# A change to a kernel

A Trainium2 kernel in Tile for eight cores. Each change is traced through the code before it is run; then its result is given, and at the end why.

## The inputs

From the reference program:

~~~python
kernel_name = 'mk_adj_preln_d2_adj_r2_1d5219'
_drawn_inputs = setup_float32
def setup_float32(seed: int=0):
    np.random.seed(seed)
    _w = jnp.asarray
    def _rec_inputs():
        import jax
        import jax.numpy as jnp
        _gk = jax.random.key(0)
        x = -0.0002928 + 1 * jax.random.normal(jax.random.fold_in(_gk, 1), (2048, 256), jnp.float32)
        _a = jax.random.bernoulli(jax.random.fold_in(_gk, 2), 0.0078125, (2048, 2048))
        _a = jnp.logical_or(_a, jnp.swapaxes(_a, -1, -2))
        _a = jnp.logical_or(_a, jnp.eye(2048, dtype=bool))
        _af = _a.astype(jnp.float32)
        _af = _af * jax.random.uniform(jax.random.fold_in(_gk, 3), (2048, 2048), jnp.float32, 0.05, 1000000000.0)
        adj = _af
        return (x, adj)
    x, adj = _rec_inputs()
    def _L0_gnn_setup():
        import jax, jax.numpy as jnp
        import numpy as np
        N_HEADS = 4
        N_HIDDEN = 256
        SLOPE = 0.01
        NEG = -1000000000.0
        key = jax.random.key(0)
        k1, k2, k3, k4 = jax.random.split(key, 4)
        N, F_IN = (4096, 256)
        h = jax.random.normal(k1, (N, F_IN), dtype=jnp.float32)
        W = jax.random.normal(k2, (F_IN, N_HIDDEN * N_HEADS), dtype=jnp.float32) * 0.05
        a = jax.random.normal(k3, (N_HEADS, 2 * N_HIDDEN, 1), dtype=jnp.float32) * 0.05
        adj_mat = jnp.where(jax.random.uniform(k4, (N, N)) < 0.01, 0.0, NEG).astype(jnp.float32)
        return {'h': h, 'adj_mat': adj_mat, 'W': W, 'a': a}
    _L0_gnn_all = _L0_gnn_setup()
    _L0_gnn_in = {k: v for k, v in _L0_gnn_all.items() if k in ('W', 'a')}
    del _L0_gnn_all
    def _L1_gnn_setup():
        import jax, jax.numpy as jnp
        import numpy as np
        N = 4096
        F_IN = 256
        F_OUT = 256
        DENSITY = 0.01
        key = jax.random.key(0)
        k_x, k_adj, k_w, k_b = jax.random.split(key, 4)
        input_features = jax.random.normal(k_x, (N, F_IN), dtype=jnp.float32)
        adj = (jax.random.uniform(k_adj, (N, N)) < DENSITY).astype(jnp.float32)
        idx = jnp.arange(N)
        adj = adj.at[idx, idx].set(1.0)
        W = jax.random.normal(k_w, (F_IN, F_OUT), dtype=jnp.float32) / np.sqrt(F_IN)
        b = jax.random.normal(k_b, (F_OUT,), dtype=jnp.float32) * 0.01
        return {'input_features': input_features, 'adj': adj, 'W': W, 'b': b}
    _L1_gnn_all = _L1_gnn_setup()
    _L1_gnn_in = {k: v for k, v in _L1_gnn_all.items() if k in ('W', 'b')}
    del _L1_gnn_all
    return {'x': x, 'adj': adj, 'L0_gnn_W': _L0_gnn_in['W'], 'L0_gnn_a': _L0_gnn_in['a'], 'L1_gnn_W': _L1_gnn_in['W'], 'L1_gnn_b': _L1_gnn_in['b']}
def setup_float32(seed=0):
    import zlib
    import numpy as np
    out = dict(_drawn_inputs(seed))
    spreads = {}
    factors = {'L1_gnn_b': 6.897}
    for name, (base, spread) in spreads.items():
        noise = np.random.default_rng([zlib.crc32(name.encode()), seed]).standard_normal(out[name].shape)
        drawn = base * np.exp(spread * noise) if base else spread * noise
        out[name] = jnp.asarray(drawn.astype(out[name].dtype))
    for name, factor in factors.items():
        out[name] = (out[name] * factor).astype(out[name].dtype)
    return out
def setup_inputs():
    return {k: jnp.asarray(v).astype(jnp.bfloat16) for k, v in setup_float32(0).items()}
~~~

## The kernel

This version passes the check below.

~~~python
import concourse.bass as bass
import concourse.tile as tile
from concourse import mybir
from concourse.libnrt import PhysicalAddress
from concourse.replica_groups import get_dma_mask_from_physical, logical_to_physical_core_id
BF = mybir.dt.bfloat16
F16 = mybir.dt.float16
F32 = mybir.dt.float32
I32 = mybir.dt.int32
ALU = mybir.AluOpType
ACT = mybir.ActivationFunctionType
AX = mybir.AxisListType
GROUPS = [list(range(8))]
N = 2048
F = 256
H = 4
NT = 16
FO = F + 1
VSQ_SAFE = (43.0 / 16.2) ** 2
KINDS = "ABAAAAABBBAAAABAABCCACACBBCCABBA"
ORDER = {
    "dve": (
        "u0 u3 u4 u14 u7 p3 u15 p0 u11 u6 p11 u12 p4 u10 p15 u5 p10 u17 p5 u9 u1 u16 p6 M0 u2 u8 p12 p2"
        " u22 u13 p16 p13 p18 u24 p22 u20 M2 R u28 u25 X p23 p19 M3 p21 u30 p20 u31 p26 u29 p31 p27 E I p28 M1"
    ),
    "act": "K W0 W1 S1 c18 c19 c21 c23 E c26 c27 I",
    "pe": (
        "a0 H0 H1 V a3 a4 a11 a10 a5 a7 a14 a6 a15 a9 a12 a2 a1 a13 a8 a16"
        " a17 a18 a22 a23 a19 a21 a20 a24 a25 I"
    ),
}
LAST = (26, 31, 30, 27, 29, 28)
SENDS = (3, 4, 6, 7)
def input_shard_spec():
    core = ("core_a", "core_b", "hbm")
    return {"x": (core, None), "adj": (core, None)}
def rank_route(arm, src_rank, dst_rank):
    base = arm.logical - arm.logical % 8
    node = arm.node_id_4
    src = PhysicalAddress.from_phys(logical_to_physical_core_id(base + src_rank, node))
    dst = PhysicalAddress.from_phys(logical_to_physical_core_id(base + dst_rank, node))
    return dst.pnc, dst.rid, get_dma_mask_from_physical(src.phys, dst.phys)
def kernel(tc, ins, outs):
    nc = tc.nc
    x, adj, W, a = ins["x"], ins["adj"], ins["L0_gnn_W"], ins["L0_gnn_a"]
    W1, b1 = ins["L1_gnn_W"], ins["L1_gnn_b"]
    out = outs[0]
    with tc.sbuf_pool(name="sb", bufs=1) as sb, tc.psum_pool(name="ps", bufs=1) as ps, tc.sbuf_pool(
        name="wk", bufs=4
    ) as wk:
        def bank(tag, shape, dt=F32, nm="pw"):
            return ps.tile(shape, dt, tag=tag, name=nm)
        xt = sb.tile([128, 2, F], BF, name="xt")
        nc.sync.dma_start(out=xt[:], in_=x[:, :].rearrange("(p t) f -> p t f", t=2))
        Wt = sb.tile([128, 2, H * F], BF, name="Wt")
        for ft in range(2):
            nc.sync.dma_start(out=Wt[:, ft, :], in_=W[ft * 128 : (ft + 1) * 128, :])
        a16 = sb.tile([16, 128], BF, name="a16")
        nc.sync.dma_start(out=a16[:], in_=a[:, :, :].flatten().rearrange("(r p) -> r p", p=128))
        adjall = sb.tile([128, 2, N], BF, name="adjall")
        adjt = [[adjall[:, t, c * 1024 : (c + 1) * 1024] for c in range(2)] for t in range(2)]
        adjr = adj[:, :].rearrange("(p t) j -> p t j", t=2)
        for t, lo, hi in ((0, 0, 1024), (0, 1024, 2048), (1, 0, 1024), (1, 1024, 1536), (1, 1536, 2048)):
            nc.sync.dma_start(out=adjall[:, t, lo:hi], in_=adjr[:, t, lo:hi])
        W1t = sb.tile([128, 2, F], BF, name="W1t")
        nc.sync.dma_start(out=W1t[:], in_=W1[:, :].rearrange("(t p) f -> p t f", p=128))
        b1t = sb.tile([128, F], BF, name="b1t")
        nc.sync.dma_start(out=b1t[:], in_=b1[:].unsqueeze(0).to_broadcast([128, F]))
        core = nc.sync.partition_id()
        def j_tile(k):
            return 2 * (k % 8) + k // 8
        def adj_block(src, t, jt):
            r = jt // 2
            s = (r % 4) * 256 + jt % 2
            return src[t][r // 4][:, s : s + 255 : 2]
        nc.scalar.preload_act_table_set("natural_log_exp_and_others")
        identt = sb.tile([128, 128], BF, name="identt")
        nc.gpsimd.memset(identt[:], 0.0)
        nc.gpsimd.affine_select(
            out=identt[:], in_=identt[:], compare_op=ALU.not_equal, fill=1.0,
            base=0, pattern=[[-1, 128]], channel_multiplier=1,
        )
        ident = identt[:]
        ones = sb.tile([128, 256], BF, name="ones")
        nc.vector.memset(ones[:], 1.0)
        hone = ones[:, 0:1]
        epst = sb.tile([128, 1], F32, name="epst")
        nc.vector.memset(epst[:], 1e-5)
        mine = sb.tile([128, 2, F], BF, name="mine")
        every2 = [sb.tile([128, 8, F], BF, name=f"res{t}") for t in range(2)]
        for t in range(2):
            nc.gpsimd.memset(every2[t][:], 0.0)
        def warmup(n):
            w_ = bank("y0", [128, 256], nm="warm")
            for _ in range(n):
                nc.tensor.matmul(w_[:], lhsT=ones[:, 0:128], rhs=ones[:], start=True, stop=True)
        def ln_a(s, nm):
            st = wk.tile([128, 6], F32, tag="bnst", name="bnst")
            nc.vector.bn_stats(st[:], s)
            mv = sb.tile([128, 2], F32, name=nm + "mv")
            nc.vector.bn_aggr(mv[:], st[:])
            return mv
        def ln_b(mv, nm):
            lnv = wk.tile([128, 1], F32, tag="lnv", name="lnv")
            nc.scalar.activation(lnv[:], mv[:, 1:2], ACT.Ln, bias=epst[:])
            rstd = sb.tile([128, 1], F32, name=nm + "rstd")
            nc.scalar.activation(rstd[:], lnv[:], ACT.Exp, scale=-0.5)
            return rstd
        def ln_relu_dve(d, s, mv, rstd):
            z = wk.tile([128, F], BF, tag="lnz", name="lnz")
            nc.vector.tensor_scalar(z[:], s, mv[:, 0:1], rstd[:], op0=ALU.subtract, op1=ALU.mult)
            nc.vector.tensor_scalar(d, z[:], 0.0, None, op0=ALU.max)
        def ln_nmr(mv, rstd, nm):
            nmr = sb.tile([128, 1], F32, name=nm + "nmr")
            nc.vector.scalar_tensor_tensor(
                nmr[:], in0=mv[:, 0:1], scalar=-1.0, in1=rstd[:], op0=ALU.mult, op1=ALU.mult
            )
            return nmr
        def ln_relu_act(d, s, rstd, nmr):
            nc.scalar.activation(d, s, ACT.Relu, bias=nmr[:], scale=rstd[:])
        amx = {}
        def amax_half(t, c):
            m = wk.tile([128, 512], BF, tag=f"mx{c}", bufs=2, name="mx")
            nc.vector.tensor_tensor(m[:], adjt[t][c][:, 0:512], adjt[t][c][:, 512:1024], op=ALU.max)
            amx[t, c] = m
        def amax_more(t, lo):
            m = amx[t, 0]
            nc.vector.tensor_tensor(m[:], m[:], adjt[t][1][:, lo : lo + 512], op=ALU.max)
        diag = sb.tile([128, 2, 128], BF, name="diag")
        def amax_comb(t):
            m = amx[t, 0]
            nc.vector.tensor_tensor(m[:], m[:], amx[t, 1][:], op=ALU.max)
        def amax_fold(t, w_):
            m = amx[t, 0]
            nc.vector.tensor_tensor(m[:, 0:w_], m[:, 0:w_], m[:, w_ : 2 * w_], op=ALU.max)
        am = sb.tile([128, 2], F32, name="am")
        def amax_max(t, w_):
            nc.vector.tensor_reduce(
                am[:, t : t + 1], amx[t, 0][:, 0:w_], axis=AX.X, op=ALU.max, negate=True
            )
        def amax_diag(t):
            nc.vector.tensor_scalar(diag[:, t, :], ident, am[:, t : t + 1], 1.0, op0=ALU.mult, op1=ALU.mult)
        def true_max_attention(sl):
            ds = bass.ds
            one = lambda nm, shape, dt=BF: sb.tile(shape, dt, name="tm_" + nm)
            zero = one("zero", [128, 128])
            nc.vector.memset(zero[:], 0.0)
            hTa = AT[:].rearrange("p (k q) i -> p k (q i)", k=2).rearrange("p k (q i) -> p k q i", i=128)
            hr = one("hr", [128, F])
            hTt = one("hTt", [128, 2, 128])
            at = one("at", [128, 16, 128])
            si = one("si", [128, 1], F32)
            hq = one("hq", [128, 2, 128])
            z = one("z", [128, 16, 128], F32)
            mx = one("mx", [128, 1], F32)
            zs = one("zs", [128, 1], F32)
            E = one("E", [128, 16, 128])
            Er = one("Er", [128, 128])
            ET = one("ET", [128, 128])
            hall = one("hall", [128, NT, F])
            adjv = adjall[:].rearrange("i t (r p u) -> i t u r p", r=8, u=2)
            zf = z[:].rearrange("i q p -> i (q p)")
            def init(k):
                nc.tensor.matmul(sl[k], lhsT=zero[:], rhs=zero[:], start=True, stop=False)
            def close(k):
                nc.tensor.matmul(sl[k], lhsT=zero[:], rhs=zero[:], start=False, stop=True)
            def turn(k, src):
                nc.tensor.matmul(sl[k], lhsT=src, rhs=ident, start=True, stop=True)
            for h in range(H):
                for u in range(2):
                    nc.vector.tensor_copy(hall[:, u * 8 : u * 8 + 8, :], every[h][u][:, :, 0:F])
                with tc.For_i(0, NT, 1) as q:
                    nc.vector.tensor_copy(hr[:], hall[:, ds(q, 1), :].rearrange("p o f -> p (o f)"))
                    for ft in range(2):
                        turn(ft, hr[:, ft * 128 : (ft + 1) * 128])
                        nc.vector.tensor_copy(hTa[:, ft, ds(q, 1), :].rearrange("f o p -> f (o p)"), sl[ft])
                with tc.For_i(0, 2, 1) as t:
                    nc.vector.tensor_copy(hr[:], hv[:, ds(t, 1), h, 0:F].rearrange("p o f -> p (o f)"))
                    for ft in range(2):
                        turn(ft, hr[:, ft * 128 : (ft + 1) * 128])
                        nc.vector.tensor_copy(hTt[:, ft], sl[ft])
                    nc.vector.tensor_copy(
                        at[:].rearrange("i (u r) p -> i u r p", u=2),
                        adjv[:, ds(t, 1)].rearrange("i o u r p -> i (o u) r p"),
                    )
                    for k in range(2):
                        nc.tensor.matmul(
                            sl[0][:, 0:1], lhsT=hTt[:, k, :], rhs=aTv[:, h, k, 0:1], start=k == 0, stop=k == 1
                        )
                    nc.vector.tensor_copy(si[:], sl[0][:, 0:1])
                    with tc.For_i(0, NT, 1) as q:
                        nc.vector.tensor_copy(hq[:], hTa[:, :, ds(q, 1), :].rearrange("f k o p -> f k (o p)"))
                        for k in range(2):
                            nc.tensor.matmul(
                                sl[0], lhsT=aTv[:, h, k, 1:2].to_broadcast([128, 128]), rhs=hq[:, k],
                                start=k == 0, stop=k == 1,
                            )
                        nc.vector.tensor_scalar(
                            z[:, ds(q, 1), :].rearrange("i o p -> i (o p)"), sl[0], si[:], None, op0=ALU.add
                        )
                    nc.vector.scalar_tensor_tensor(zf, in0=zf, scalar=0.01, in1=zf, op0=ALU.mult, op1=ALU.max)
                    nc.vector.tensor_tensor(z[:], z[:], at[:], op=ALU.add)
                    nc.vector.tensor_reduce(mx[:], zf, axis=AX.X, op=ALU.max, negate=True)
                    nc.scalar.activation(E[:].rearrange("i q p -> i (q p)"), zf, ACT.Exp, bias=mx[:], accum_out=zs[:])
                    nc.vector.tensor_scalar(zs[:], zs[:], float(H), None, op0=ALU.mult)
                    nc.vector.reciprocal(zs[:], zs[:])
                    init(1)
                    init(2)
                    with tc.For_i(0, NT, 1) as q:
                        nc.vector.tensor_copy(Er[:], E[:, ds(q, 1), :].rearrange("i o p -> i (o p)"))
                        nc.vector.tensor_copy(hr[:], hall[:, ds(q, 1), :].rearrange("p o f -> p (o f)"))
                        turn(0, Er[:])
                        nc.vector.tensor_copy(ET[:], sl[0])
                        for k in range(2):
                            nc.tensor.matmul(
                                sl[1 + k], lhsT=ET[:], rhs=hr[:, k * 128 : (k + 1) * 128], start=False, stop=False
                            )
                    for k in range(2):
                        close(1 + k)
                        acc_ = x1[:, ds(t, 1), k * 128 : (k + 1) * 128].rearrange("i o f -> i (o f)")
                        nc.vector.scalar_tensor_tensor(
                            acc_, in0=sl[1 + k], scalar=zs[:], in1=acc_, op0=ALU.mult, op1=ALU.add
                        )
        sched = tc.manual_schedule(
            engines={
                mybir.EngineType.PE, mybir.EngineType.Activation, mybir.EngineType.DVE, mybir.EngineType.Pool
            }
        )
        sched.__enter__()
        warmup(14)
        mv0 = ln_a(xt[:, 0, :], "l00")
        rs0 = ln_b(mv0, "l00")
        mv1 = ln_a(xt[:, 1, :], "l01")
        rs1 = ln_b(mv1, "l01")
        z0 = [wk.tile([128, F], BF, tag="lnz", name="lnz") for t in range(2)]
        for t, (mv, rs) in enumerate(((mv0, rs0), (mv1, rs1))):
            nc.vector.tensor_scalar(z0[t][:], xt[:, t, :], mv[:, 0:1], rs[:], op0=ALU.subtract, op1=ALU.mult)
        for t in range(2):
            nc.vector.tensor_scalar(mine[:, t, :], z0[t][:], 0.0, None, op0=ALU.max)
        WT = [sb.tile([128, 8, 128], BF, name=f"WT{ft}") for ft in range(2)]
        hT = sb.tile([128, 2, F], BF, name="hT")
        pT = bank("x0", [128, 2, F], BF)
        def w_trans(ft, half, eng_copy, tag):
            p = bank(tag, [128, 4, 128], BF)
            for c in range(4):
                lo = (half * 4 + c) * 128
                nc.tensor.transpose(p[:, c, :], Wt[:, ft, lo : lo + 128], ident)
            eng_copy(WT[ft][:, half * 4 : half * 4 + 4, :], p[:])
        w_trans(0, 0, nc.scalar.copy, "x1")
        aT = sb.tile([128, 16], BF, name="aT")
        pa = bank("y1", [128, 16], BF)
        nc.tensor.transpose(pa[:], a16[:], ident[0:16, 0:16])
        nc.vector.tensor_copy(aT[:], pa[:])
        aTv = aT[:].rearrange("p (h s t) -> p h t s", h=H, s=2, t=2)
        w_trans(0, 1, nc.vector.tensor_copy, "x2")
        w_trans(1, 0, nc.scalar.copy, "x3")
        for t in range(2):
            for dt in range(2):
                nc.tensor.transpose(
                    pT[:, dt, t * 128 : (t + 1) * 128], mine[:, t, dt * 128 : (dt + 1) * 128], ident
                )
        amax_half(0, 0)
        w_trans(1, 1, nc.scalar.copy, "y2")
        nc.scalar.copy(hT[:], pT[:])
        GT = sb.tile([128, NT, 2, 128], BF, name="GT")
        AT = sb.tile([128, NT, F], BF, name="AT")
        pG = {}
        def g_trans(t, q, tag):
            p = bank(tag, [128, 4, 128], nm="pG")
            pG[t, q] = p
            for k in range(4):
                nc.tensor.matmul(
                    p[:, k, :], lhsT=adj_block(adjt, t, j_tile(q * 4 + k)), rhs=ident, start=k == 0, stop=False
                )
        def g_max(t, q):
            nc.tensor.matmul(
                pG[t, q][:], lhsT=ones[:, 0:128], rhs=diag[:, t : t + 1, :].to_broadcast([128, 4, 128]),
                start=False, stop=True,
            )
        def g_exp(t, q):
            nc.scalar.activation(GT[:, q * 4 : q * 4 + 4, t, :], pG[t, q][:], ACT.Exp)
        pv = bank("y3", [128, 2, 2 * H])
        def vmm(ft, heads):
            for h in heads:
                for dt in range(2):
                    nc.tensor.matmul(
                        pv[:, ft, h * 2 : h * 2 + 2], lhsT=WT[ft][:, h * 2 + dt, :], rhs=aTv[:, h, dt, :],
                        start=dt == 0, stop=dt == 1,
                    )
        amax_half(0, 1)
        amax_comb(0)
        g_trans(0, 2, "y1")
        vmm(0, range(H))
        vmm(1, (0, 1))
        g_trans(0, 3, "x1")
        vmm(1, (2, 3))
        V = sb.tile([128, 2, H, 2], BF, name="V")
        nc.scalar.copy(V[:].rearrange("p t h s -> p t (h s)"), pv[:])
        ssq = sb.tile([128, 1], BF, name="ssq")
        vsq = wk.tile([128, 16], F32, tag="vsq", name="vsq")
        with nc.allow_low_precision(reason="compared with a bound that has slack"):
            nc.scalar.activation(vsq[:], pv[:].rearrange("p t c -> p (t c)"), ACT.Square, accum_out=ssq[:])
        gate = sb.tile([128, 2], F32, name="gate")
        flag = sb.tile([1, 1], I32, name="flag")
        g_trans(0, 0, "x2")
        pdq = bank("x3", [128, 2 * H + 1])
        pd = pdq[:, 0 : 2 * H].rearrange("p (t h) -> p t h", t=2)
        pq = pdq[:, 2 * H : 2 * H + 1]
        for t in range(2):
            for ft in range(2):
                nc.tensor.matmul(
                    pd[:, t, :], lhsT=hT[:, ft, t * 128 : (t + 1) * 128], rhs=V[:, ft, :, 1],
                    start=ft == 0, stop=ft == 1,
                )
        hW = {}
        def h_w(t, hp, tag):
            p = hW[t, hp] = bank(tag, [128, 2, F], nm="hW")
            for ft in range(2):
                nc.tensor.matmul(
                    p[:], lhsT=hT[:, ft, t * 128 : (t + 1) * 128], rhs=Wt[:, ft, hp * 2 * F : (hp + 1) * 2 * F],
                    start=ft == 0, stop=ft == 1,
                )
        nc.tensor.matmul(pq, lhsT=ones[:, 0:128], rhs=ssq[:], start=True, stop=True)
        amax_half(1, 0)
        amax_fold(0, 256)
        nc.vector.tensor_scalar(gate[:, 0:1], pq, VSQ_SAFE, None, op0=ALU.is_le)
        nc.vector.tensor_scalar(gate[:, 1:2], pq, VSQ_SAFE, -0.99, op0=ALU.is_le, op1=ALU.mult)
        nc.vector.tensor_scalar(flag[:], gate[0:1, 0:1], 0.5, None, op0=ALU.is_lt)
        amax_fold(0, 128)
        amax_more(1, 0)
        amax_max(0, 128)
        dmine = sb.tile([128, 2, H], F32, name="dmine")
        amax_more(1, 512)
        amax_diag(0)
        amax_max(1, 512)
        amax_diag(1)
        nc.scalar.copy(dmine[:], pd)
        vmine = sb.tile([128, 2, H], F32, name="vmine")
        nc.scalar.activation(vmine[:], pd, ACT.Exp, scale=gate[:, 0:1])
        dall = sb.tile([128, 8, 8], F32, name="dall")
        hv = sb.tile([128, 2, H, FO], BF, name="hv")
        every = [[sb.tile([128, 8, FO], BF, name=f"ev{h}{t}") for t in range(2)] for h in range(H)]
        cch = tc.collective(
            replica_groups=GROUPS, shared_outs=[dall[:]] + [e[:] for eh in every for e in eh], sems=9, stream="gh"
        )
        cc = cch.__enter__()
        arrivals, waited = [], []
        def arrived():
            for sem, inc, dst in arrivals[len(waited) :]:
                waited.append(dst)
                cc.wait_inc(sem, inc, acquire=[dst])
        def share(dst, src):
            k = len(arrivals)
            inc = cc.remote_dma_broadcast_einops(dst, src, remote_sem=cc.sems[k], repeat="R p f -> S p R f")
            arrivals.append((cc.sems[k], inc, dst))
            if k == 0:
                arrived()
        def share_h(h, t):
            if h < 2:
                nc.scalar.activation(hv[:, t, h, 0:F], hW[t, 0][:, h, :], ACT.Copy, scale=vmine[:, t, h : h + 1])
            else:
                nc.gpsimd.tensor_scalar(
                    hv[:, t, h, 0:F], hw2[t][:, h - 2, :], vmine[:, t, h : h + 1], 1.0, op0=ALU.mult, op1=ALU.mult
                )
            share(every[h][t][:], hv[:, t, h, :])
        share(dall[:], dmine[:].rearrange("p t h -> p (t h)"))
        h_w(0, 0, "x0")
        hw2 = [sb.tile([128, 2, F], BF, name=f"hw2{t}") for t in range(2)]
        huge = sb.tile([128, 1], F32, name="huge")
        nc.gpsimd.tensor_scalar(huge[:], gate[:, 0:1], -1e30, 1e30, op0=ALU.mult, op1=ALU.add)
        nc.gpsimd.tensor_scalar(
            hv[:, :, :, F : F + 1], vmine[:].unsqueeze(3), float(H), huge[:], op0=ALU.mult, op1=ALU.add
        )
        share_h(0, 0)
        C = sb.tile([128, H, F], BF, name="C")
        S99 = sb.tile([128, H, F], F32, name="S99")
        pS = []
        def s_rows(hp):
            p = bank(("y2", "y1")[hp], [128, 2, F])
            pS.append(p)
            for h2 in range(2):
                for ft in range(2):
                    h = hp * 2 + h2
                    nc.tensor.matmul(
                        p[:, h2, :], lhsT=V[:, ft, h, 0:1].to_broadcast([128, 128]), rhs=hT[:, ft, :],
                        start=ft == 0, stop=ft == 1,
                    )
        s_rows(0)
        h_w(1, 0, "y0")
        g_trans(0, 1, "x3")
        g_max(0, 0)
        g_trans(1, 0, "y2")
        r = sb.tile([128, NT, H], F32, name="r")
        nd = sb.tile([128, NT, H], F32, name="nd")
        dv = dall[:].rearrange("p r (t h) -> p (r t) h", t=2)
        nc.scalar.activation(C[:, 0:2, :], pS[0][:], ACT.Exp, scale=gate[:, 1:2])
        share_h(1, 0)
        nc.scalar.activation(r[:], dv, ACT.Exp, scale=gate[:, 1:2])
        nc.gpsimd.tensor_scalar(nd[:], dv, gate[:, 1:2], 1.0, op0=ALU.mult, op1=ALU.mult)
        share_h(0, 1)
        Us, Ps = {}, {}
        def u_dve(i):
            h0, jt = i // 16 * 2, j_tile(i % 16)
            U = wk.tile([128, 2, F], BF, tag="U", bufs=8, name="U")
            for h in range(2):
                nc.vector.tensor_scalar(
                    U[:, h, :], C[:, h0 + h, :], r[:, jt, h0 + h : h0 + h + 1], 1.0, op0=ALU.mult, op1=ALU.max
                )
            Us[i] = U
        def u_act(i):
            h0, jt = i // 16 * 2, j_tile(i % 16)
            U = wk.tile([128, 2, F], BF, tag="UA", bufs=3, name="UA")
            for h in range(2):
                nc.scalar.activation(
                    U[:, h, :], S99[:, h0 + h, :], ACT.Relu, bias=nd[:, jt, h0 + h : h0 + h + 1]
                )
            nc.scalar.activation(U[:], U[:], ACT.Exp)
            Us[i] = U
        def product(i, eng):
            P = wk.tile([128, 2, F], BF, tag="P", bufs=32, name="P")
            g = GT[:, i % 16 : i % 16 + 1].rearrange("p k t i -> p k (t i)")
            eng.tensor_tensor(P[:], Us[i][:], g.to_broadcast([128, 2, F]), op=ALU.mult)
            Ps[i] = P
        pending = [(2, 0), (3, 0), (2, 1), (3, 1)]
        O = {}
        uses = [i for tok in ORDER["pe"].split() for i in [int(tok[1:] or -1)] if tok[0] == "a"] + list(LAST)
        def attend(i, h2, t):
            h, k = i // 16 * 2 + h2, i % 16
            nc.tensor.matmul(
                O[h, t][:, 0:FO], lhsT=Ps[i][:, h2, t * 128 : (t + 1) * 128], rhs=every[h][k // 8][:, k % 8, :],
                start=i in (uses[0], uses[16]), stop=i in (uses[15], uses[31]),
            )
        A = [[sb.tile([128, N // 2], BF, name=f"A{t}{c}") for c in range(2)] for t in range(2)]
        acc = sb.tile([128, 2, N // 2], BF, name="acc")
        def row_acc(t):
            nc.gpsimd.tensor_tensor(acc[:, t], A[t][0][:], A[t][1][:], op=ALU.add)
        x1 = sb.tile([128, 2, F], F32, name="x1")
        h1 = [sb.tile([128, F], BF, name=f"h1{t}") for t in range(2)]
        every1 = [sb.tile([128, 8, F], BF, name=f"ev1{t}") for t in range(2)]
        rz = sb.tile([128, 2, H], F32, name="rz")
        Y = sb.tile([128, 2, F], F32, name="Y")
        def recip(t, h):
            nc.vector.reciprocal(rz[:, t, h : h + 1], O[h, t][:, F:FO])
        def add_head(t, h):
            nc.vector.scalar_tensor_tensor(
                x1[:, t, :], in0=O[h, t][:, 0:F], scalar=rz[:, t, h : h + 1], in1=x1[:, t, :], op0=ALU.mult, op1=ALU.add
            )
        mvs = {}
        def layer_norm(t, between=lambda: None):
            st = wk.tile([128, 6], F32, tag="bnst", name="bnst")
            nc.vector.bn_stats(st[:], x1[:, t, :])
            between()
            mv = sb.tile([128, 2], F32, name=f"l1{t}mv")
            nc.vector.bn_aggr(mv[:], st[:])
            mvs[t] = mv
        zps = [sb.tile([128, F], BF, name=f"zp{t}") for t in range(2)]
        def layer_sub(t):
            nc.vector.tensor_scalar(zps[t][:], x1[:, t, :], mvs[t][:, 0:1], 0.0, op0=ALU.subtract, op1=ALU.max)
        def layer_rstd(t):
            return ln_b(mvs[t], f"l1{t}")
        def layer_out(cc, t, rs):
            if t:
                nc.vector.tensor_scalar(h1[t][:], zps[t][:], rs[:], None, op0=ALU.mult)
            else:
                nc.scalar.activation(h1[t][:], zps[t][:], ACT.Copy, scale=rs[:])
            return cc.remote_dma_broadcast_einops(
                every1[t][:], h1[t][:], remote_sem=cc.sems[t], repeat="R p f -> S p R f"
            )
        pc = []
        def colcnt(half):
            for jp in range(half * 4, half * 4 + 4):
                for k in range(2):
                    for t in range(2):
                        nc.tensor.matmul(
                            pc[0][:, jp, k, t : t + 1], lhsT=adj_block(A, t, jp * 2 + k), rhs=hone,
                            start=True, stop=True,
                        )
        pA = {}
        def a_trans(jp, tag):
            p = pA[jp] = bank(tag, [128, 2, 2, 128], BF)
            for k in range(2):
                for t in range(2):
                    nc.tensor.transpose(p[:, k, t, :], adj_block(A, t, jp * 2 + k), ident)
        def a_copy(jp, act):
            p = pA[jp]
            dst = AT[:, jp * 2 : jp * 2 + 2, :]
            if act:
                nc.scalar.copy(dst, p[:].rearrange("p k t i -> p k (t i)"))
            else:
                nc.vector.tensor_copy(dst, p[:].rearrange("p k t i -> p k (t i)"))
        g_max(1, 0)
        g_max(0, 1)
        g_trans(1, 1, "y3")
        g_max(1, 1)
        g_max(0, 2)
        g_trans(1, 2, "x0")
        g_max(1, 2)
        g_max(0, 3)
        g_trans(1, 3, "y0")
        g_max(1, 3)
        g_exp(0, 0)
        g_exp(1, 0)
        share_h(1, 1)
        for q in range(1, 4):
            for t in range(2):
                g_exp(t, q)
        def attends(i):
            for h2 in range(2):
                for t in range(2):
                    attend(i, h2, t)
        def begin(ph):
            arrived()
            if ph:
                cch.__exit__(None, None, None)
            for k, tag in enumerate((("x2", "x3", "y2", "y3"), ("y1", "x1", "x0", "y0"))[ph]):
                O[k // 2 + 2 * ph, k % 2] = bank(tag, [128, 512], nm="O")
        done, counts = set(), {"c": 0, "q": 0, "b": 0}
        def ready(eng, tok):
            kind, i = tok[0], int(tok[1:] or -1)
            if kind == "p":
                return ("u" if KINDS[i] == "A" else "c") + tok[1:] in done
            if kind == "c":
                return counts["c"] - counts["q"] < 3
            if kind == "b" and counts["b"] + 1 in SENDS and f"W{pending[0][1]}" not in done:
                return False
            if kind == "b":
                return "u" + tok[1:] in done
            if kind == "a":
                return ("b" if KINDS[i] == "B" else "p") + tok[1:] in done and (i < 16 or not pending)
            if kind == "R":
                return all(f"a{k}" in done for k in range(16))
            if kind == "E":
                return ("X" if eng == "dve" else "R") in done
            if kind == "K":
                return "V" in done
            if kind == "W":
                return f"H{i}" in done
            if kind == "S":
                return i == 0 or "K" in done
            if kind == "u" and i >= 16:
                return "K" in done
            if kind == "X":
                return "Eact" in done
            if kind == "r":
                return f"M{2 * i}" in done and f"M{2 * i + 1}" in done
            return True
        def emit(eng, tok):
            kind, i = tok[0], int(tok[1:] or -1)
            if kind == "u":
                u_dve(i)
            elif kind == "c":
                u_act(i)
                counts["c"] += 1
            elif kind == "p":
                product(i, nc.vector)
                counts["q"] += KINDS[i] == "C"
            elif kind == "b":
                product(i, nc.gpsimd)
                counts["b"] += 1
                if counts["b"] in SENDS:
                    share_h(*pending.pop(0))
            elif kind == "M":
                t, c = i // 2, i % 2
                nc.vector.tensor_scalar(A[t][c][:], adjt[t][c], 0.0, None, op0=ALU.not_equal)
            elif kind == "S":
                hs = slice(2 * i, 2 * i + 2)
                nc.scalar.activation(S99[:, hs], C[:, hs], ACT.Ln)
            elif kind == "a":
                if i in (uses[0], uses[16]):
                    begin(i // 16)
                attends(i)
            elif kind == "R":
                for h in (1, 0):
                    for t in range(2):
                        recip(t, h)
            elif kind == "E" and eng == "act":
                for t in range(2):
                    nc.scalar.activation(Y[:, t, :], O[1, t][:, 0:F], ACT.Copy, scale=rz[:, t, 1:2])
            elif kind == "E":
                for t in range(2):
                    add_head(t, 0)
            elif kind == "X":
                nc.gpsimd.tensor_tensor(x1[:], Y[:], xt[:], op=ALU.add)
            elif kind == "H":
                h_w(i, 1, ("x0", "x1")[i])
            elif kind == "V":
                s_rows(1)
            elif kind == "K":
                nc.scalar.activation(C[:, 2:4, :], pS[1][:], ACT.Exp, scale=gate[:, 1:2])
            elif kind == "W":
                nc.scalar.copy(hw2[i][:], hW[i, 1][:])
            elif kind == "r":
                row_acc(i)
            done.add(tok + eng if kind == "E" else tok)
        queues = {eng: order.split() for eng, order in ORDER.items()}
        queues["pool"] = []
        for tok in queues["dve"]:
            if tok[0] == "u" and KINDS[int(tok[1:])] == "B":
                queues["pool"].append("b" + tok[1:])
            if tok in "XI":
                queues["pool"].append(tok)
        queues["dve"].remove("X")
        queues["pool"] += ["r0", "r1"]
        while any(queues.values()):
            moved = False
            if all(q and q[0] == "I" for q in queues.values()) and "Edve" in done:
                arrived()
                unsafe = nc.values_load(
                    flag[:],
                    skip_runtime_bounds_check_because="a comparison wrote it",
                )
                slots = [bank(tag, [128, 128], nm="slot") for tag in ("x2", "x3", "y2", "y3")]
                with tc.If(unsafe > 0):
                    true_max_attention([slot[:] for slot in slots])
                for q in queues.values():
                    q.pop(0)
                moved = True
            for eng in ("pe", "pool", "act", "dve"):
                q = queues[eng]
                if q and q[0] != "I" and ready(eng, q[0]):
                    emit(eng, q.pop(0))
                    moved = True
            assert moved, queues
        cnts = sb.tile([128, 8, 2], F32, name="cnts")
        cntr = sb.tile([128, 8, 2], F32, name="cntr")
        rows = sb.tile([128, 2], F32, name="rows")
        Zb = {(t, half): sb.tile([128, 2, 128], BF, name=f"Zb{t}{half}") for t in range(2) for half in range(2)}
        for z_ in Zb.values():
            nc.gpsimd.memset(z_[:], 0.0)
        with tc.collective(
            replica_groups=GROUPS, shared_outs=[every1[0][:], every1[1][:], cntr[:]], sems=3, stream="g1"
        ) as cc:
            def last(t, heads, lo, hi):
                for h in heads:
                    for i in LAST[lo:hi]:
                        attend(i, h - 2, t)
            last(0, (3,), 0, 6)
            last(0, (2,), 0, 6)
            recip(0, 3)
            add_head(0, 3)
            recip(0, 2)
            add_head(0, 2)
            layer_norm(0)
            layer_sub(0)
            rs = layer_rstd(0)
            inc0 = layer_out(cc, 0, rs)
            last(1, (3,), 0, 6)
            last(1, (2,), 0, 6)
            recip(1, 3)
            add_head(1, 3)
            pc.append(bank("x2", [128, 8, 2, 2], nm="pc"))
            colcnt(0)
            a_trans(0, "x3")
            a_copy(0, True)
            recip(1, 2)
            add_head(1, 2)
            layer_norm(1)
            a_trans(1, "y2")
            a_copy(1, True)
            colcnt(1)
            layer_sub(1)
            rs = layer_rstd(1)
            inc1 = layer_out(cc, 1, rs)
            nc.vector.tensor_reduce(cnts[:], pc[0][:], axis=AX.X, op=ALU.add)
            incc = cc.remote_dma_broadcast_einops(
                cntr[:], cnts[:], remote_sem=cc.sems[2], rearrange="R p S f -> S p R f"
            )
            for jp, tag in ((2, "y3"), (3, "y1"), (4, "x0"), (5, "x2"), (6, "x3"), (7, "y0")):
                a_trans(jp, tag)
            for jp in range(2, 8):
                a_copy(jp, jp % 2 == 0)
            for t, inc in ((0, inc0), (1, inc1)):
                cc.wait_inc(cc.sems[t], inc, acquire=[every1[t][:]])
            cc.wait_inc(cc.sems[2], incc, acquire=[cntr[:]])
        deg = sb.tile([128, 2], F32, name="deg")
        rdeg = sb.tile([128, 2], F32, name="rdeg")
        for w_ in (512, 256, 128):
            if w_ == 256:
                nc.vector.tensor_reduce(deg[:], cntr[:].rearrange("p r t -> p t r"), axis=AX.X, op=ALU.add)
            if w_ == 128:
                nc.vector.reciprocal(rdeg[:], deg[:])
            nc.vector.tensor_tensor(acc[:, :, 0:w_], acc[:, :, 0:w_], acc[:, :, w_ : 2 * w_], op=ALU.add)
        nc.vector.tensor_reduce(rows[:], acc[:, :, 0:128], axis=AX.X, op=ALU.add)
        chunks = [(t, half) for t in range(2) for half in range(2)]
        c0, c1, d0, d1 = chunks
        Z = {}
        def z_bank(c, ft, tag):
            Z[c, ft] = bank(tag, [128, 64], nm="Z")
        def z_part(tj, c, ft, rs=range(8)):
            lo = c[0] * 128 + c[1] * 64
            for r in rs:
                nc.tensor.matmul(
                    Z[c, ft][:], lhsT=every1[tj][:, r, ft * 128 : (ft + 1) * 128],
                    rhs=AT[:, 2 * r + tj, lo : lo + 64],
                    start=tj == 0 and r == 0, stop=tj == 1 and r == 7,
                )
        for (c, ft), tag in zip(
            [(c, ft) for c in chunks for ft in range(2)], ("x1", "y1", "x0", "x2", "x3", "y0", "y2")
        ):
            z_bank(c, ft, tag)
        for rs in (range(6), range(6, 8)):
            for c, ft in Z:
                z_part(0, c, ft, rs)
        ratio = sb.tile([128, 2], F32, name="ratio")
        nc.vector.tensor_tensor(ratio[:], rows[:], rdeg[:], op=ALU.mult)
        def x1b(t):
            nc.vector.scalar_tensor_tensor(
                x1[:, t, :], in0=b1t[:], scalar=ratio[:, t : t + 1], in1=x1[:, t, :], op0=ALU.mult, op1=ALU.add
            )
        x1b(0)
        with tc.collective(replica_groups=GROUPS, shared_outs=[e[:] for e in every2], sems=4, stream="g2") as cc:
            def z_copy(c, ft):
                t, half = c
                nc.scalar.copy(Zb[c][:, ft, half * 64 : half * 64 + 64], Z[c, ft][:])
            def z_out(c, tag):
                t, half = c
                rows_ = slice(half * 64, half * 64 + 64)
                pz = bank(tag, [128, F], nm="pz")
                for ft in range(2):
                    nc.tensor.matmul(pz[:], lhsT=Zb[c][:, ft, :], rhs=W1t[:, ft, :], start=ft == 0, stop=ft == 1)
                nc.vector.scalar_tensor_tensor(
                    every2[t][rows_, 0, :], in0=pz[rows_, :], scalar=rdeg[rows_, t : t + 1], in1=x1[rows_, t, :],
                    op0=ALU.mult, op1=ALU.add,
                )
            def z_last(c, fts=(0, 1)):
                for ft in fts:
                    z_part(1, c, ft)
                    z_copy(c, ft)
            z_last(c0)
            z_last(c1)
            z_out(c0, "y3")
            x1b(1)
            z_last(d0)
            z_out(c1, "x1")
            z_bank(d1, 1, "y1")
            z_part(0, d1, 1)
            z_last(d1, (0,))
            z_out(d0, "x0")
            z_last(d1, (1,))
            z_out(d1, "x2")
            for arm in tc.SwitchCoreId([mybir.EngineType.Pool], n=128):
                rank = arm.logical % 8
                if rank:
                    pid, rid, mask = rank_route(arm, rank, 0)
                    for k, (t, half) in enumerate(chunks):
                        rows_ = slice(half * 64, half * 64 + 64)
                        cc.remote_dma(
                            every2[t][rows_, rank, :], every2[t][rows_, 0, :], remote_sem=cc.sems[k],
                            pid=pid, routing_id=rid, dma_engine_mask=mask,
                        )
                else:
                    cc.wait_entry_barrier(synchronizes=[])
                    total = sum(bin(rank_route(arm, r, 0)[2]).count("1") for r in range(1, 8))
                    for k, (t, half) in enumerate(chunks):
                        cc.wait_inc(cc.sems[k], total, acquire=[every2[t][half * 64 : half * 64 + 64]])
        sched.__exit__(None, None, None)
        outr = out[:, :].rearrange("(r p t) f -> p r t f", r=8, t=2)
        with tc.If(core == 0):
            for t, half in chunks:
                rows_ = slice(half * 64, half * 64 + 64)
                nc.sync.dma_start(out=outr[rows_, :, t, :], in_=every2[t][rows_])
~~~

## The check

Each version is built for the chip and then run in the instruction-level simulator with its race detector on. The run must end, and the outputs must be finite and agree with the reference within bounds. A version can fail by a data race, a semaphore race, a deadlock, NaN or inf, wrong values, a read of memory that it has not written, or a refusal by the build. The simulator fills memory that was never written with NaN and refuses most reads of bytes that still belong to an earlier tile. Tile gives a tile its slot at its first write; tiles of one tag take their slots in the order in which the code first writes them, while other ready work may be reordered; a deadlock over slots is found when the kernel is built. The race detector takes semaphore waits and drains, with what follows from them, as order. Queue order serves between TensorE's matmuls and transposes, except in the row-tile case below; on another engine it does not order a compute instruction's write after an earlier compute instruction's read, whatever the distance. It also counts as data races, when nothing orders them, two engines on one PSUM bank and 32-partition quadrant, reads included; two matmuls from different row tiles of one tiling mode into one bank and quadrant; and two Pool instructions in which different Q7 cores both read or both write the same 16 partitions, the cores being counted from each operand's start partition. A wait on an engine's compute instruction covers its earlier compute instructions. Most reads of SBUF or PSUM bytes last written under another tensor's name are refused, padding included.

## Change 1, to the kernel above

~~~diff
--- before.py
+++ after.py
@@ -17,19 +17,19 @@
 NT = 16
 FO = F + 1
 VSQ_SAFE = (43.0 / 16.2) ** 2
-KINDS = "ABAAAAABBBAAAABAABCCACACBBCCABBA"
+KINDS = "AAAAAAABBABABAACBCCAAACAACAABABA"
 ORDER = {
     "dve": (
-        "u0 u3 u4 u14 u7 p3 u15 p0 u11 u6 p11 u12 p4 u10 p15 u5 p10 u17 p5 u9 u1 u16 p6 M0 u2 u8 p12 p2"
-        " u22 u13 p16 p13 p18 u24 p22 u20 M2 R u28 u25 X p23 p19 M3 p21 u30 p20 u31 p26 u29 p31 p27 E I p28 M1"
+        "u4 u0 u2 u1 p2 u7 u11 p0 p4 u5 u9 u12 p5 p1 M2 u13 p9 p11 u3 u24 p3 u29 p15 u10 u14 u8 p13 u6"
+        " p14 u19 u16 p6 u30 u28 p24 u21 M1 R M3 u23 p19 p21 u20 p22 p20 X p18 p17 p23 u31 u27 p25 E I p27 p29 u26 p31 p26 M0"
     ),
-    "act": "K W0 W1 S1 c18 c19 c21 c23 E c26 c27 I",
+    "act": "K W0 W1 S1 c15 S0 c17 c18 c22 c25 E I",
     "pe": (
-        "a0 H0 H1 V a3 a4 a11 a10 a5 a7 a14 a6 a15 a9 a12 a2 a1 a13 a8 a16"
-        " a17 a18 a22 a23 a19 a21 a20 a24 a25 I"
+        "a0 V H0 H1 a2 a1 a4 a5 a7 a9 a3 a11 a12 a15 a10 a13 a14 a6 a8 a16"
+        " a19 a21 a22 a18 a17 a20 a23 I a24 a25"
     ),
 }
-LAST = (26, 31, 30, 27, 29, 28)
+LAST = (30, 28, 27, 29, 31, 26)
 SENDS = (3, 4, 6, 7)
 def input_shard_spec():
     core = ("core_a", "core_b", "hbm")
@@ -147,6 +147,8 @@
             nc.vector.memset(zero[:], 0.0)
             hTa = AT[:].rearrange("p (k q) i -> p k (q i)", k=2).rearrange("p k (q i) -> p k q i", i=128)
             hr = one("hr", [128, F])
+            vh = one("vh", [128, 4])
+            own = one("own", [128, 2, F])
             hTt = one("hTt", [128, 2, 128])
             at = one("at", [128, 16, 128])
             si = one("si", [128, 1], F32)
@@ -166,16 +168,20 @@
                 nc.tensor.matmul(sl[k], lhsT=zero[:], rhs=zero[:], start=False, stop=True)
             def turn(k, src):
                 nc.tensor.matmul(sl[k], lhsT=src, rhs=ident, start=True, stop=True)
-            for h in range(H):
-                for u in range(2):
-                    nc.vector.tensor_copy(hall[:, u * 8 : u * 8 + 8, :], every[h][u][:, :, 0:F])
+            with tc.For_i(0, H, 1) as h:
+                nc.vector.tensor_copy(
+                    hall[:].rearrange("p (u r) f -> p u r f", u=2),
+                    evt[:, ds(h, 1), :, :, 0:F].rearrange("p o u r f -> p (o u) r f"),
+                )
+                nc.vector.tensor_copy(vh[:], aT[:, ds(h * 4, 4)])
+                nc.vector.tensor_copy(own[:], hv[:, :, ds(h, 1), 0:F].rearrange("p t o f -> p t (o f)"))
                 with tc.For_i(0, NT, 1) as q:
                     nc.vector.tensor_copy(hr[:], hall[:, ds(q, 1), :].rearrange("p o f -> p (o f)"))
                     for ft in range(2):
                         turn(ft, hr[:, ft * 128 : (ft + 1) * 128])
                         nc.vector.tensor_copy(hTa[:, ft, ds(q, 1), :].rearrange("f o p -> f (o p)"), sl[ft])
                 with tc.For_i(0, 2, 1) as t:
-                    nc.vector.tensor_copy(hr[:], hv[:, ds(t, 1), h, 0:F].rearrange("p o f -> p (o f)"))
+                    nc.vector.tensor_copy(hr[:], own[:, ds(t, 1), :].rearrange("p o f -> p (o f)"))
                     for ft in range(2):
                         turn(ft, hr[:, ft * 128 : (ft + 1) * 128])
                         nc.vector.tensor_copy(hTt[:, ft], sl[ft])
@@ -185,14 +191,14 @@
                     )
                     for k in range(2):
                         nc.tensor.matmul(
-                            sl[0][:, 0:1], lhsT=hTt[:, k, :], rhs=aTv[:, h, k, 0:1], start=k == 0, stop=k == 1
+                            sl[0][:, 0:1], lhsT=hTt[:, k, :], rhs=vh[:, k : k + 1], start=k == 0, stop=k == 1
                         )
                     nc.vector.tensor_copy(si[:], sl[0][:, 0:1])
                     with tc.For_i(0, NT, 1) as q:
                         nc.vector.tensor_copy(hq[:], hTa[:, :, ds(q, 1), :].rearrange("f k o p -> f k (o p)"))
                         for k in range(2):
                             nc.tensor.matmul(
-                                sl[0], lhsT=aTv[:, h, k, 1:2].to_broadcast([128, 128]), rhs=hq[:, k],
+                                sl[0], lhsT=vh[:, 2 + k : 3 + k].to_broadcast([128, 128]), rhs=hq[:, k],
                                 start=k == 0, stop=k == 1,
                             )
                         nc.vector.tensor_scalar(
@@ -339,9 +345,10 @@
         nc.scalar.activation(vmine[:], pd, ACT.Exp, scale=gate[:, 0:1])
         dall = sb.tile([128, 8, 8], F32, name="dall")
         hv = sb.tile([128, 2, H, FO], BF, name="hv")
-        every = [[sb.tile([128, 8, FO], BF, name=f"ev{h}{t}") for t in range(2)] for h in range(H)]
+        evt = sb.tile([128, H, 2, 8, FO], BF, name="evt")
+        every = [[evt[:, h, t] for t in range(2)] for h in range(H)]
         cch = tc.collective(
-            replica_groups=GROUPS, shared_outs=[dall[:]] + [e[:] for eh in every for e in eh], sems=9, stream="gh"
+            replica_groups=GROUPS, shared_outs=[dall[:]] + [e for eh in every for e in eh], sems=9, stream="gh"
         )
         cc = cch.__enter__()
         arrivals, waited = [], []
@@ -362,7 +369,7 @@
                 nc.gpsimd.tensor_scalar(
                     hv[:, t, h, 0:F], hw2[t][:, h - 2, :], vmine[:, t, h : h + 1], 1.0, op0=ALU.mult, op1=ALU.mult
                 )
-            share(every[h][t][:], hv[:, t, h, :])
+            share(every[h][t], hv[:, t, h, :])
         share(dall[:], dmine[:].rearrange("p t h -> p (t h)"))
         h_w(0, 0, "x0")
         hw2 = [sb.tile([128, 2, F], BF, name=f"hw2{t}") for t in range(2)]
~~~

### Trace

1. The hunks in order.
 - `KINDS` and the "dve", "act" and "pe" orders change. They touch the tags `U` (8 slots), `UA` (3) and `P` (32), the tiles `S99`, `C`, `A` and `GT`, and the `O` banks. "act" gains `S0`, and `LAST` is permuted.
 - `true_max_attention` gains `vh` [128,4] and `own` [128,2,256].
 - Its head loop becomes `For_i` and reads `evt`, `aT` and `hv` at dynamic offsets.
 - `aTv[:, h, k, 0:1]` and `aTv[:, h, k, 1:2]` become `vh[:, k : k + 1]` and `vh[:, 2 + k : 3 + k]`.
 - The eight `every` tiles become slices of one tile `evt` [128,4,2,8,257]. `shared_outs` and `share_h` take those slices.

2. Tokens against kinds. The indices with a `c` token are 15, 17, 18, 22 and 25. The `u` tokens without a `p` are 7, 8, 10, 12, 16, 28 and 30, and they become pool tokens. `KINDS` is read as agreeing with these lists: 20 A, 7 B and 5 C. Seven B products meet `SENDS = (3, 4, 6, 7)`, so all four `pending` entries leave, at b10, b8, b30 and b28.

3. PE order. The sixteen tokens a0 2 1 4 5 7 9 3 11 12 15 10 13 14 6 8 cover 0 to 15 once. Next come 16 19 21 22 18 17 20 23 24 25, and `LAST` gives 30 28 27 29 31 26: 32 distinct indices. So `start` falls on 0 and 16, and `stop` on 8 and 26. Each group opens and closes once.

4. Does the emission loop stall?
 - PE runs a0 after p0, then V, H0 and H1. That frees K, W0 and W1, and K frees `u24`, the first u with i ≥ 16.
 - b10 and b8 need W0, and b30 and b28 need W1; both are emitted early.
 - a16 needs `pending` empty, which b28 gives after u28.
 - R needs a0 to a15; the last suppliers, p6 and b8, stand before R.
 - For `c`, the count allows c15, c17 and c18. p15 admits c22, and p22 (after R) admits c25. Act `E` then has R, X follows, and dve `E` follows p25.
 - All four queues reach `I` with `Edve` done. No assertion fires.

5. `U` slots. The 20th allocation is u30, and p24 comes later in the DVE order. Strict rotation would make u30 wait for u24's slot. In the old order u8 was the 17th allocation and stood before p12, the reader of the 9th, so strict rotation cannot be the rule. With a free pool, the live A tiles at u30 are 24, 29 and 19. The B tiles are released by Pool, whose products before X need no later DVE token. That leaves room, and no slot cycle shows.

6. The ACT order: `"K W0 W1 S1 c15 S0 c17 c18 c22 c25 E I"`. Token S1 gives `hs = slice(2, 4)`, and `nc.scalar.activation(S99[:, hs], C[:, hs], ACT.Ln)` writes heads 2 and 3 only. Which heads does c15 read? In `u_act(15)`, `h0 = i // 16 * 2` is 15 // 16 * 2 = 0. So `S99[:, h0 + h, :]` reads `S99[:, 0, :]` and `S99[:, 1, :]`.

7. Does something else write heads 0 and 1 of `S99` first? The tile is created by `sb.tile([128, H, F], F32, name="S99")`. The only statement that writes it is the `S` branch of `emit`. S0 gives `hs = slice(0, 2)`, and it stands right after c15 in the queue. `ready` for `c` tests only `counts["c"] - counts["q"] < 3`, with no test for an S token. The loop pops from the front, so c15 is always emitted before S0.

8. Could scheduling turn the two round? Activation is in the `manual_schedule` set, and dependencies follow the traced order. The later S0 is a write after c15's read, so it is ordered after it. The Trainium skill also says that ScalarE's queue is strict FIFO. The read comes before the write on every schedule. S1 has given the tile its slot, but 512 of its 1024 fp32 columns, those of heads 0 and 1, are unwritten.

9. Was this safe in the old order? There every `c` index was 18 or more, so h0 was 2 and S1 sufficed. c15 is the first head-pair-0 tile made on ACT. c17, c18, c22 and c25 give h0 = 2 and are covered by S1; S0 serves c15 alone and comes one token late.

10. What follows from it? The two Relu activations of c15 take never-written bytes, which hold NaN, with bias `nd[:, jt, h]`. Their `U` goes through `Exp`, p15 and a15 into `O[0, t]` and `O[1, t]`. The first event is the read itself.

11. `evt`. Its slices `evt[:, h, t]` have shape [128,8,257], the shape of the former tiles, and 32,896 bytes per partition replace eight times 4,112, the same total. `attend` reads `every[h][k // 8][:, k % 8, :]`, 257 contiguous columns. The waits acquire the same slices, and `arrived()` precedes both `begin` and the `If`. This closes.

12. `vh`. `aT` columns run (h s t), so `ds(h * 4, 4)` gives s0t0, s0t1, s1t0, s1t1. `vh[:, k]` is then s=0, t=k, and `vh[:, 2 + k]` is s=1, t=k, the same values as before. `own` copies `hv[:, :, ds(h, 1), 0:F]` to [128,2,256]. `hall` viewed as (u r) matches u*8 + r. All are bf16 SBUF copies on VectorE, legal there. The added data is 8 + 1,024 bytes; the total is not formed here.

13. The other moved tokens. M0 comes after `I`, and r0 needs M0 and M1, both emitted before the queues empty. `colcnt` follows. p26, p27, p29 and p31 precede the `last` calls. H0 and H1 use x0 and x1; W0 and W1 read those banks before phase 1 takes them.

14. Weighing. The loop form, `evt` and the slot order hold up. The one fault is c15 before S0, certain on every schedule and met in the first phase. The forecast is a read of `S99[:, 0:2, :]` before anything has written it. A report as NaN is the lesser possibility, as the same bytes then flow on.

Verdict before the run: it reads memory that it has not written, or goes out of bounds (chance of passing: 4 in 100).

### Result

The version read memory that it had not written, or went out of bounds.

~~~text
concourse.bass_interp.WorkerFailure: Worker process crashed during simulation: 2 (exit code 1), 4 (exit code 1), 5 (exit code 1), 7 (exit code 1)
Worker 2 raised RuntimeError: Attempt to read data for sbuf tensor S99_303 (id: 53) accessed memory that's uninitialized
(The other workers' errors are in this exception's `raised`, and on stderr.)
~~~

## Trying a fix

Steps 6 to 8 found it: the uninitialized read of `S99_303` that worker 2 reports matches `c15` reading heads 0 and 1 of `S99` before token `S0` writes them. `S0` has to precede `c15`; the other `c` tokens need only `S1`.

~~~diff
--- before.py
+++ after.py
@@ -24,5 +24,5 @@
         " p14 u19 u16 p6 u30 u28 p24 u21 M1 R M3 u23 p19 p21 u20 p22 p20 X p18 p17 p23 u31 u27 p25 E I p27 p29 u26 p31 p26 M0"
     ),
-    "act": "K W0 W1 S1 c15 S0 c17 c18 c22 c25 E I",
+    "act": "K W0 W1 S1 S0 c15 c17 c18 c22 c25 E I",
     "pe": (
         "a0 V H0 H1 a2 a1 a4 a5 a7 a9 a3 a11 a12 a15 a10 a13 a14 a6 a8 a16"
~~~

`S1` and `S0` now fill all four heads of `S99` before any `u_act`, and `C[:, 0:2]` is written long before. No tile or byte is added. `c15` is emitted one token later, still well ahead of `p15`, and the three `UA` slots keep their order. The remaining risk is a fault behind the first one, in the `evt` slices, the dynamic head loop or the late `M0`; none shows in the code. Chance of passing: 88 in 100.

The patched version passed the check.

The run confirms that writing `S99[:, 0:2]` before `c15` removes the refused read, and that no second fault stops this check; the patched version was not run on a chip. The patch cures the fault and keeps `c15` on ScalarE. It gives up only the place of `S0` behind `c15`. `evt` ran in this version but was not tested alone. `vh`, `own` and the dynamic head loop are used only inside the `If` branch, and the passing result does not say whether that branch was taken.

## Why change 1 failed

The rule, that unwritten bytes may as a rule not be read, is in the check and the message. The kernel before the change issued only `c18` and above, all with h0 = 2, for which `S1` was enough. A chip would be harmed too (not run): the code traces `S0` after the read, and the Trainium skill calls ScalarE's queue strict FIFO, so `c15` would take whatever those SBUF bytes held into the attention sums of heads 0 and 1.

The trace in hindsight. Steps 6 to 8 decided it, and they hold. Recounted: 7 B and 5 C kinds, `u30` as the 20th `U` allocation, 32,896 bytes per partition for `evt`. Step 5 rested on an inference about the slot rule; since the failure came during simulation, the build found no slot cycle, which settles that doubt. The patched version leaves the dynamic head loop, `vh` and `own` in place and passed, so none of them was a second fault that this check meets. The later path in step 10, NaN through `p15` and `a15`, was not reached, because the simulator refused the read first.

To carry over. When a token order is permuted or a tile moves to another engine, check for each consumer which slice it reads and that the token writing that slice stands earlier, above all where the readiness test does not name it.
